# A change to a kernel

A Trainium2 kernel in raw Bass. Each change is traced through the code before it is run; then its result is given, and at the end why.

## The inputs

From the reference program:

~~~python
kernel_name = 'mk_flamingo_gated_d1_seqx_r4_b375f2'
~~~

The reference program's inputs, by name, type and shape:

~~~text
x: float32 [4, 512, 512]
ctx_1024: float32 [4, 512, 256]
g_xattn: float32 [1]
g_ffn: float32 [1]
L0_xattn_in_proj_w: float32 [512, 256]
L0_xattn_conv_w: float32 [512, 4]
L0_xattn_conv_b: float32 [512]
L0_xattn_x_proj_w: float32 [48, 512]
L0_xattn_dt_proj_w: float32 [512, 16]
L0_xattn_dt_proj_b: float32 [512]
L0_xattn_A_log: float32 [512, 16]
L0_xattn_D: float32 [512]
L0_ffn_W1: float32 [7, 512, 512]
L0_ffn_Wg: float32 [7, 512, 512]
L0_ffn_W2: float32 [7, 512, 512]
L0_ffn_Ws1: float32 [512, 512]
L0_ffn_Wsg: float32 [512, 512]
L0_ffn_Ws2: float32 [512, 512]
L0_ffn_gate_w: float32 [512, 7]
L0_ffn_gate_b: float32 [7]
L0_ffn_biases: float32 [7]
~~~

## The kernel

This version passes the check below. Parts that the changes do not touch are left out, as marked.

~~~python
from contextlib import ExitStack
import concourse.bass as bass
from concourse import mybir
F32 = mybir.dt.float32
F32R = mybir.dt.float32r
ALU = mybir.AluOpType
ACT = mybir.ActivationFunctionType
AX_X = mybir.AxisListType.X
P = 128
NAMES = ["x", "ctxT", "g_xattn", "g_ffn", "in_wT", "conv_w", "conv_b", "xproj_wT", "dt_wT", "dt_b", "A_log", "D",
         "W1", "Wg", "W2", "Ws1", "Wsg", "Ws2", "gate_w", "gate_b", "biases", "ident", "earlier"]
def gated_block(nc, t, out):
    NB, L, DI = t["x"].shape
    DM = t["ctxT"].shape[1]
    NE = t["W1"].shape[0]
    DS = t["A_log"].shape[1]
    DC = t["conv_w"].shape[1]
    DR = t["dt_wT"].shape[0] // 5
    XP = 5 * DR
    XC = 3 * DR
    DRP = XP
    TOP_K = 3
    EPS = 1e-5
    T = DI // P
    KM = DM // P
    STEPS = NE + 1
    assert L == DI and t["W1"].shape[1:] == (DI, DI)
    assert DS == 16 and DR == 16 and NE == 7 and NB >= 3
    xd_dram = nc.dram_tensor("xd_scratch", (NB, 3 * DS, L), F32, kind="Internal").ap()
    xin_dram = nc.dram_tensor("xin_scratch", (NB, P, T, L), F32, kind="Internal").ap()
    split_dram = nc.dram_tensor("split_scratch", (STEPS, 3, P, T, 2 * DI), F32, kind="Internal").ap()
    with ExitStack() as ctx:
        def sb(name, shape, dt=F32):
            return ctx.enter_context(nc.sbuf_tensor(name, shape, dt))
        def sem(name):
            return ctx.enter_context(nc.semaphore(name))
# ... lines 37 to 57 left out
        earlier = sb("earlier", [P, NE, NE])
# ... lines 59 to 97 left out
        ps_h1 = [ctx.enter_context(nc.psum_tensor(f"ps_h1{i}", [P, L], F32)) for i in range(2)]
        ps_hg = ctx.enter_context(nc.psum_tensor("ps_hg", [P, L], F32))
        ps_y = [ctx.enter_context(nc.psum_tensor(f"ps_y{i}", [P, L], F32)) for i in range(3)]
        ps_mid = [ctx.enter_context(nc.psum_tensor(f"ps_mid{i}", [P, L], F32)) for i in range(2)] + [ps_y[2]]
# ... lines 102 to 181 left out
        RING = len(bc_ld)
# ... lines 183 to 194 left out
        WARM_START, WARM_CONV, WARM_NORM, WARM_UP = 9, 5, 24, 4
        NCONV = 2
        NCONST = 12
        def some(count):
            return not (isinstance(count, int) and count <= 0)
        def half(w, j, low):
            part = w_split[w][:, j, low * DI:(low + 1) * DI]
            return part.rearrange("p (k c) -> p k c", k=T) if w < 2 else part
        block = ctx.enter_context(nc.Block())
        def stage_bank(m, et):
            q = T * (m - 1) + et
            return (ps_y[1 + q % 2], q - 2) if q < T else (ps_y[1], T - 2 if q == T else q - 1)
        def conv_in(m, et):
            return dA[0][:, et, :] if some(m) else conv_ps[et][:]
        def bcast(a, n):
            return a.rearrange("(a n) -> a n", a=1).broadcast_to([P, n])
        FRONT = ["xproj", "init0", "dt0", "init1", "dt1", "ccols", "dt2", "init2", "dt3", "init3", "z0", "z1", "z2", "z3"]
        FIRST_FRONT = ["xproj", "dt0", "dt1", "dt2", "dt3", "ccols", "z0", "z1", "z2", "z3"]
        NFIRST = len(FIRST_FRONT)
        LATE_FRONT = [name for name in FRONT if not name.startswith("init")]
        COLS = list(range(0, DS - 1, 3)) + [DS - 2]
        ROWS = [n for n in range(DS) if n not in COLS]
        NC = len(COLS)
        MID_TURN = len(FRONT) + T * DS + T // 2 + 2
        LATE_TURN = len(LATE_FRONT) + T * (len(ROWS) + 1) + T // 2 + 2
        def late(m):
            return not (isinstance(m, int) and m <= 1)
        def turns(b):
            return MID_TURN // 2 + LATE_TURN // 2 * (b - 1) if late(b + 1) else 0
        FIRST_BANKS = [p % 2 for p in range(NFIRST)] + [q % 3 for q in range(T * DS)] + [i % 2 for i in range(T // 2)]
        MID_FIRST = [FIRST_BANKS.count(bank) for bank in range(2)]
        assert NFIRST % 2 == 0 and MID_TURN % 2 == 0 and LATE_TURN % 2 == 0
        def mid(m, place):
            if not some(m):
                bank = FIRST_BANKS[place]
                return bank, FIRST_BANKS[:place].count(bank)
            return place % 2, 1 + place // 2 + MID_FIRST[place % 2] + turns(m - 1)
        def taken(m, place):
            bank, before = mid(m, place)
            return mid_read[bank], before + 1
        def mid_router(b, place):
            return place, MID_FIRST[place] + turns(b)
        def front_names(m):
            return LATE_FRONT if late(m) else FRONT if some(m) else FIRST_FRONT
        def front_place(m, name):
            return front_names(m).index(name)
        def sum_place(m, n, i):
            if not late(m):
                return len(front_names(m)) + T * n + i
            return len(front_names(m)) + T * ROWS.index(n) + i
        def cols_place(m, i):
            return sum_place(m, DS - 1, i) + T
        def column_place(m, i):
            return len(front_names(m)) + T * (len(ROWS) + 1 if late(m) else DS) + i
        @block.sync
        def _(sp):
# ... lines 251 to 259 left out
            def load_ctx(m):
                into, loaded = (next_ctxT, next_ctx_ld) if m % 2 else (ctxT[:], ctx_ld)
                if m > 1:
                    sp.wait_ge(inproj_done, T * (m - 1))
                sp.dma_start(into, t["ctxT"][bass.ds(m, 1)].rearrange("a (k p) l -> p (a k) l", p=P)).then_inc(loaded, 16)
            def load_xin(m):
                sp.wait_ge(scan_done, 2 * (DS * m - 1))
                sp.dma_start(dA[0][:], xin_dram[bass.ds(m, 1)].rearrange("a p t l -> p (a t) l")).then_inc(xin_ld, 16)
            def load_x(m):
                if some(m):
                    sp.wait_ge(scan_done, 2 * DS * m)
                sp.dma_start(dA[1][:], t["x"][bass.ds(m, 1)].rearrange("a (i p) d -> p (a i) d", p=P)).then_inc(xz_ld, 16)
            def load_x_rows(m):
                sp.wait_ge(da_ready, T * DS * (m + 1))
                sp.dma_start(x_rows[:], t["x"][bass.ds(m, 1)].rearrange("a (i p) d -> p (a i) d", p=P)).then_inc(xres_ld, 16)
            def store_xd(m):
                sp.wait_ge(*taken(m, front_place(m, "xproj")))
                count = 3 * DS if late(m) else DS
                sp.dma_start(xd_dram[bass.ds(m, 1)].rearrange("a r l -> (a r) l")[0:count], xdbl[DR:DR + count, :]).then_inc(xd_st, 16)
            def load_b(m, n):
                if n < RING:
                    sp.wait_ge(xd_st, 16 * (m + 1))
                else:
                    sp.wait_ge(bmul_done, 2 * (DS * m + n - RING + 1))
                src = xd_dram[bass.ds(m, 1)][:, bass.ds(n, 1), :].rearrange("a r l -> (a r) l").broadcast_to([P, L])
                sp.dma_start(b_all[n % RING][:], src).then_inc(bc_ld[n % RING], 16)
            def load_c(m, k):
                used = NC * (m - 2) + k
                if used < 2:
                    sp.wait_ge(wgl, T * STEPS)
                    sp.wait_ge(xd_st, 16 * (m + 1))
                elif k < 2:
                    sp.wait_ge(xd_st, 16 * (m + 1))
                if used >= 2:
# ... lines 294 to 296 left out
            def load_matrix(w, name, hi, lo, step, e):
                if some(step):
                    sp.wait_ge(hi, T * step)
                    sp.wait_ge(lo, T * step)
                src = t[name] if e is None else t[name][bass.ds(e, 1)].rearrange("a d h -> (a d) h")
                sp.dma_start(w_raw[w][:], src.rearrange("(k p) h -> p k h", p=P)).then_inc(raw_ld[w], 16)
            def load_up(step, e):
                load_matrix(0, "Ws1" if e is None else "W1", w1h, w1l, step, e)
                load_matrix(1, "Wsg" if e is None else "Wg", wgh, wgl, step, e)
            def load_down(step, e):
                load_matrix(2, "Ws2" if e is None else "W2", w2h, w2l, step, e)
            def store_part(w, step, j):
                hi, lo = ((w1h, w1l), (wgh, wgl), (w2h, w2l))[w]
                sp.wait_ge(hi, T * step + j + 1)
                sp.wait_ge(lo, T * step + j + 1)
                dst = split_dram[bass.ds(step, 1)][:, w, :, j, :].rearrange("a p c -> (a p) c")
                sp.dma_start(dst, w_split[w][:, j, :].bitcast(F32)).then_inc(split_st[w][j], 16)
            def store_up(step, tiles=range(T)):
                for j in tiles:
                    store_part(0, step, j)
                    store_part(1, step, j)
            def store_down(step):
                for j in range(T):
                    store_part(2, step, j)
            def fetch_part(w, b, e, j):
                step = STEPS * b + e
                if w == 0:
                    sp.wait_ge(h1_done, T * (step - 1) + j + 1)
                elif w == 1:
                    sp.wait_ge(hg_done, T * (step - 1) + j + 1)
                elif j == 0:
                    sp.wait_ge(y_done, T * step)
                sp.wait_ge(split_st[w][j], 16 * STEPS)
                src = split_dram[bass.ds(e, 1)][:, w, :, j, :].rearrange("a p c -> (a p) c")
                sp.dma_start(w_split[w][:, j, :].bitcast(F32), src).then_inc(split_ld[w][j], 16)
            def fetch_up(b, e, tiles=range(T)):
                for j in tiles:
                    fetch_part(0, b, e, j)
                    fetch_part(1, b, e, j)
            def fetch_down(b, e):
                for j in range(T):
                    fetch_part(2, b, e, j)
# ... lines 339 to 433 left out
        def _(pe):
            def three_passes(out_, lhs, rhs, sides, first, last):
                for q, (a, c) in enumerate(sides):
                    mm = pe.matmul(out_, lhs[a], rhs[c], start=first and q == 0, stop=last and q == len(sides) - 1)
                return mm
            def keep_warm(count, bank):
                for _ in range(count):
                    pe.matmul(bank[:], gw[:, 0, :], gw[:].rearrange("p k e -> p (k e)"),
                              start=True, stop=True).then_inc(warm, 1)
            def in_proj(m, et, part=range(KM)):
# ... lines 444 to 446 left out
                else:
                    bank, before = stage_bank(m, et)
                    if before >= 0 and 0 in part:
                        pe.wait_ge(in_staged, before + 1)
                    if et == 0 and 0 in part:
                        if m % 2:
                            pe.wait_ge(next_ctx_ld, 16 * ((m + 1) // 2))
# ... lines 454 to 460 left out
            def mid_free(bank, before):
                if some(before):
                    pe.wait_ge(mid_read[bank], before)
            def front(m, *names):
                for name in names:
# ... lines 466 to 468 left out
                    if kind == "xproj":
                        for et in range(T):
                            pe.wait_ge(u_ready, T * m + et + 1)
                            mm = pe.matmul(ps[0:XP, :], xproj_w[:, et, :], u[:, et, :], start=et == 0, stop=et == T - 1)
                    elif kind == "init":
                        for et in range(T):
                            pe.wait_ge(ud_ready, T * (m - 1) + et + 1)
                            mm = pe.transpose(ps[:, et * P:(et + 1) * P], st[0][:, et, i * P:(i + 1) * P], ident[:])
                    elif kind == "dt":
                        pe.wait_ge(dt_low, m + 1)
                        mm = pe.matmul(ps[:], dt_w[:, i * P:(i + 1) * P], dt_x[:], start=True, stop=True)
                    elif kind == "ccols":
                        pe.wait_ge(*taken(m, front_place(m, "xproj")))
                        for i in range(T):
# ... lines 483 to 488 left out
            def first_init(i):
                for et in range(T):
                    mm = pe.matmul(first_y[i][:, et * P:(et + 1) * P], u[:, et, i * P:(i + 1) * P], diag_D[:, et, :],
                                   start=et == 0, stop=False)
                mm.then_inc(init_done, 1)
            def first_add(n, i):
                pe.wait_ge(*taken(0, sum_place(0, n, i)))
                pe.matmul(first_y[i][:], ident[:], y_rows[:, i, :], start=False, stop=n == DS - 1).then_inc(first_sum, 1)
            def state_to_rows(m, n, i):
                if late(m) and n in COLS:
                    return
                bank, before = mid(m, sum_place(m, n, i))
                pe.wait_ge(scan_done, 2 * (DS * m + n + 1))
                mid_free(bank, before)
                for et in range(T):
                    mm = pe.transpose(ps_mid[bank][:, et * P:(et + 1) * P], st[n % 2][:, et, i * P:(i + 1) * P], ident[:])
                mm.then_inc(mid_done[bank], 1)
            def columns_to_rows(m, i):
                bank, before = mid(m, cols_place(m, i))
                pe.wait_ge(col_added, T * NC * (m - 1))
                mid_free(bank, before)
                for et in range(T):
                    mm = pe.transpose(ps_mid[bank][:, et * P:(et + 1) * P], y_cols[:, et, i * P:(i + 1) * P], ident[:])
                mm.then_inc(mid_done[bank], 1)
            def x2_to_columns(m):
                for i in range(T):
                    pe.wait_ge(x2_ready, T * m + i + 1)
                    if i < T // 2:
                        bank, before = mid(m, column_place(m, i))
                        ps, done = ps_mid[bank], mid_done[bank]
                        mid_free(bank, before)
                    else:
                        ps, done = ps_h1[i % 2], col_done
                        if some(m):
                            pe.wait_ge(t_done, T * STEPS * m)
                    for k in range(T):
                        mm = pe.transpose(ps[:, k * P:(k + 1) * P], st[0][:, i, k * P:(k + 1) * P], ident[:])
                    mm.then_inc(done, 1)
            def router_columns(b):
                bank, before = mid_router(b, 0)
                mid_free(bank, before)
                for k in range(T):
                    mm = three_passes(ps_mid[bank][:], [gw[:, k, :]], [x_hi[:, k, :], x_lo[:, k, :]],
                                      ((0, 0), (0, 1)), k == 0, k == T - 1)
                mm.then_inc(mid_done[bank], 1)
            def router_rows(b):
                bank, before = mid_router(b, 1)
                pe.wait_ge(mid_read[0], mid_router(b, 0)[1] + 1)
                mid_free(bank, before)
                for i in range(T):
                    mm = pe.transpose(ps_mid[bank][:, i * P:(i + 1) * P], xdbl[:, i * P:(i + 1) * P], ident[:])
                mm.then_inc(mid_done[bank], 1)
            def weights_ready(w, step, j):
                if isinstance(step, int) and step < STEPS:
                    hi, lo = ((w1h, w1l), (wgh, wgl), (w2h, w2l))[w]
                    pe.wait_ge(hi, T * step + j + 1)
                    pe.wait_ge(lo, T * step + j + 1)
                else:
                    pe.wait_ge(split_ld[w][j], 16 * (step - STEPS + 1))
            def up(step, j):
                weights_ready(0, step, j)
                if j >= 2:
                    pe.wait_ge(t_done, T * step + j - 1)
                product(ps_h1[j % 2], 0, j).then_inc(h1_done, 1)
            def gate(step, j):
                weights_ready(1, step, j)
                if j >= 1:
                    pe.wait_ge(h_made, T * step + j)
                product(ps_hg, 1, j).then_inc(hg_done, 1)
            def first_up():
                weights_ready(0, 0, 0)
                pe.wait_ge(xh_ready, T)
                pe.wait_ge(col_read, 1)
                for k in range(T):
                    three_passes(ps_h1[0][:], [half(0, 0, low)[:, k, :] for low in (0, 1)], [x_hi[:, k, :]],
                                 ((0, 0), (1, 0)), k == 0, False)
                pe.wait_ge(col_read, T // 2)
                for k in range(T):
                    mm = pe.matmul(ps_h1[0][:], half(0, 0, 0)[:, k, :], x_lo[:, k, :], start=False, stop=k == T - 1)
                mm.then_inc(h1_done, 1)
            def product(ps, w, j):
                for k in range(T):
                    mm = three_passes(ps[:], [half(w, j, low)[:, k, :] for low in (0, 1)],
                                      [x_hi[:, k, :], x_lo[:, k, :]], ((0, 0), (0, 1), (1, 0)), k == 0, k == T - 1)
                return mm
            def down_high(step, tiles):
                for j in range(T):
                    pe.wait_ge(hh_ready, T * step + j + 1)
                    weights_ready(2, step, j)
                    for i in tiles:
                        three_passes(ps_y[i % 3][:], [h_hi[:, j, i * P:(i + 1) * P]], [half(2, j, 0), half(2, j, 1)],
                                     ((0, 0), (0, 1)), j == 0, False)
            def down_low(step, tiles):
                for i in tiles:
                    for j in range(T):
                        pe.wait_ge(hl_ready, T * step + j + 1)
                        mm = pe.matmul(ps_y[i % 3][:], h_lo[:, j, i * P:(i + 1) * P], half(2, j, 0),
                                       start=False, stop=j == T - 1)
                    mm.then_inc(y_done, 1)
            def step_(step, between=lambda g: None, before_down=None):
                for j in range(T):
                    if j or some(step):
                        up(step, j)
                    else:
                        first_up()
                    between(2 * j)
                    gate(step, j)
                    between(2 * j + 1)
                if some(step):
                    pe.wait_ge(acc_done, T * step)
                down_high(step, (0, 1))
                between(2 * T)
                down_low(step, (0, 1))
                between(2 * T + 1)
                down_high(step, (2,))
                down_low(step, (2,))
                between(2 * T + 2)
                pe.wait_ge(acc_done, T * step + 1)
                down_high(step, (3,))
                down_low(step, (3,))
                between(2 * T + 3)
            def shared_step(b, m=None):
                def between(g):
                    if g == 1:
                        router_columns(b)
                    if g == 3:
                        router_rows(b)
                    if m is not None:
                        names = {5: ("xproj", "init0"), 6: ("dt0", "init1"), 7: ("dt1", "ccols"), 8: ("dt2", "init2"),
                                 9: ("dt3", "init3"), 10: ("z0", "z1")}.get(g, ())
                        if not late(m):
                            names = {7: ("dt1",), 8: ("ccols", "dt2", "init2")}.get(g, names)
                        front(m, *[name for name in names if name in front_names(m)])
                if some(b):
                    pe.wait_ge(col_read, T // 2 * (b + 1))
                step_(STEPS * b, between)
            def state_sums(m, first):
                def between(g):
                    n = first + g // T
                    if 0 <= n < DS:
                        state_to_rows(m, n, g % T)
                    if late(m) and first == DS - 1 and g in (T, T + 1):
                        columns_to_rows(m, 2 * (g - T))
                        columns_to_rows(m, 2 * (g - T) + 1)
                    if first == DS - 1 and g == 2 * T + 2:
                        x2_to_columns(m)
                return between
            def batch(b, m):
                shared_step(b, m)
                step_(STEPS * b + 1, lambda g: front(m, *{4: ("z2",), 5: ("z3",)}.get(g, ())))
                for e in range(2, NE):
                    step_(STEPS * b + e, state_sums(m, 3 * (e - 2)))
                step_(STEPS * b + NE, state_sums(m, DS - 1))
            pe.wait_ge(setup_v, 1)
            keep_warm(WARM_START, ps_h1[0])
            pe.wait_ge(in_w_ld, 16)
            pe.wait_ge(ctx_ld, 16)
            for et in range(T):
                in_proj(0, et)
            in_proj(1, 0)
            pe.wait_ge(const_ld, 16 * NCONST)
            keep_warm(WARM_CONV, ps_mid[0])
            front(0, "xproj")
            in_proj(1, 1)
            pe.wait_ge(dt_w_low, 1)
            front(0, "dt0", "dt1", "dt2", "dt3", "ccols")
            pe.wait_ge(diag_made, T)
            for i in range(T):
                first_init(i)
            front(0, "z0", "z1")
            in_proj(1, 2)
            front(0, "z2", "z3")
            in_proj(1, 3)
            for n in range(DS):
                if n == 0:
                    state_to_rows(0, n, 0)
                    state_to_rows(0, n, 1)
                    pe.wait_ge(in_staged, T)
                    state_to_rows(0, n, 2)
                else:
                    for i in range(3):
                        state_to_rows(0, n, i)
                q = n // 2
                if n < DS - 2:
                    in_proj(2 + q // T, q % T, (n % 2,))
                elif n == DS - 2:
                    in_proj(2 + q // T, q % T)
                first_add(n, 0)
                state_to_rows(0, n, 3)
                for i in range(1, T):
                    first_add(n, i)
            pe.wait_ge(in_staged, T * (NB - 1))
            pe.wait_ge(setup_v, 4)
            keep_warm(WARM_NORM, ps_y[1])
            x2_to_columns(0)
            keep_warm(WARM_UP, ps_y[1])
            batch(0, 1)
            with pe.Fori(1, NB - 1) as b:
                batch(b, b + 1)
            shared_step(NB - 1)
            with pe.Fori(1, STEPS) as e:
                step_(STEPS * (NB - 1) + e)
        @block.scalar
        def _(act):
            first = [
                (conv_w[:], t["conv_w"].rearrange("(t p) c -> p t c", p=P)),
                (conv_b[:], t["conv_b"]),
            ]
            small = [
                (xproj_w[:], t["xproj_wT"].rearrange("(t p) c -> p t c", p=P)),
                (dt_raw, t["dt_wT"]),
                (D_col[:], t["D"]),
                (gates[:, 0:1], bcast(t["g_xattn"], 1)),
                (gates[:, 1:2], bcast(t["g_ffn"], 1)),
            ]
            def front_conv(m, tiles=range(T)):
                if some(m):
                    act.wait_ge(bmul_done, 2 * DS * m)
                if some(m):
                    act.wait_ge(xin_ld, 16 * m)
                for et in tiles:
                    if not some(m):
                        act.wait_ge(inproj_done, et + 1)
                    act.activation(u[:, et, :], conv_in(m, et), ACT.Identity, bias=conv_b[:, et:et + 1],
                                   scale=conv_w[:, et, DC - 1:DC]).then_inc(tap0_done, 1)
            def table(func):
                if loads:
                    act.wait_ge(table_in, len(loads))
                loads.append(func)
                act.activation(table_out[:], ones[:], func).then_inc(table_in, 1)
            def front_silu(m, tiles=range(T)):
                for et in tiles:
                    if some(m):
                        act.wait_ge(conv_done, T * (DC - 1) * m + T * (DC - 2) + et + 1)
                    else:
                        act.wait_ge(conv_done, (DC - 1) * (et + 1))
                    act.activation(u[:, et, :], u[:, et, :], ACT.Silu).then_inc(u_ready, 1)
            def front_z(m, tiles):
                if some(m):
                    act.wait_ge(acc_done, T * (STEPS * (m - 1) + 1))
                for i in tiles:
                    bank, before = mid(m, front_place(m, f"z{i}"))
                    act.wait_ge(mid_done[bank], before + 1)
                    act.activation(z2[:, i, :], ps_mid[bank][:], ACT.Silu if some(m) else ACT.Copy).then_inc(mid_read[bank], 1)
            def first_z_silu(tiles):
                for i in tiles:
                    act.wait_ge(*taken(0, front_place(0, f"z{i}")))
                    act.activation(z2[:, i, :], z2[:, i, :], ACT.Silu).then_inc(first_z, 1)
            def scale_u(m):
                into = y_cols if late(m) else st[0]
                if late(m):
                    act.wait_ge(w1l, T * STEPS)
                    act.wait_ge(y_ready, T * m)
                for et in range(T):
                    act.wait_ge(u_ready, T * m + et + 1)
                    act.activation(into[:, et, :], u[:, et, :], ACT.Copy, scale=D_col[:, et:et + 1]).then_inc(ud_ready, 1)
            def front_init(m, i):
                if late(m):
                    return
                if i == 0 and some(m):
                    act.wait_ge(x1_ready, T * m)
                bank, before = mid(m, front_place(m, f"init{i}"))
                act.wait_ge(mid_done[bank], before + 1)
                act.activation(y_rows[:, i, :], ps_mid[bank][:], ACT.Copy).then_inc(mid_read[bank], 1)
            def front_xd(m):
                bank, before = mid(m, front_place(m, "xproj"))
                act.wait_ge(mid_done[bank], before + 1)
                act.activation(dt_x[:], ps_mid[bank][0:XP, :], ACT.Copy).then_inc(dt_high, 1)
                if some(m):
                    act.wait_ge(xd_st, 16 * m)
                act.activation(xdbl[0:XP], ps_mid[bank][0:XP, :], ACT.Copy).then_inc(mid_read[bank], 1)
            def front_ccols(m):
                bank, before = mid(m, front_place(m, "ccols"))
                act.wait_ge(mid_done[bank], before + 1)
                ps = ps_mid[bank][:].rearrange("p (t n) -> p t n", t=T)[:, :, XC:XC + DS]
                act.activation(c_cols[:], ps, ACT.Copy).then_inc(mid_read[bank], 1)
# ... lines 765 to 773 left out
            def front_ln(m, tiles):
                if 0 in tiles:
                    if some(m):
                        act.wait_ge(xh_ready, T * m)
                for et in tiles:
                    act.wait_ge(e_ready, T * m + et + 1)
                    act.activation(st[0][:, et, :], dA[0][:, et, :], ACT.Ln, bias=ones[:, 0:1]).then_inc(ln_ready, 1)
            def decay(m, n, et):
                odd = n % 2
                if et == 0:
                    act.wait_ge(zero_done, 2 * m + 1 + odd)
                if et % 2 == 0 and some(DS * m + n - 1):
                    act.wait_ge(scan_done, 2 * (DS * m + n - 2) + et // 2 + 1)
                act.activation(dA[odd][:, et, 1:L], delta[:, et, 1:L], ACT.Exp,
                               scale=neg_A[:, et, n:n + 1]).then_inc(da_ready, 1)
            def decays(m, first, last):
                for q in range(first, last):
                    if q < T * DS:
                        decay(m, q // T, q % T)
            def first_scale(n, i):
                bank, before = mid(0, sum_place(0, n, i))
                if n:
                    act.wait_ge(first_sum, T * (n - 1) + i + 1)
                act.wait_ge(mid_done[bank], before + 1)
                act.activation(y_rows[:, i, :], ps_mid[bank][:], ACT.Copy, scale=c_cols[:, i, n:n + 1]).then_inc(mid_read[bank], 1)
# ... lines 799 to 817 left out
            def router_exp(b):
                act.wait_ge(r_sub, b + 1)
                act.activation(probs[:], logits[:], ACT.Exp).then_inc(r_exp, 1)
            def router_columns(b):
                bank, before = mid_router(b, 0)
                act.wait_ge(mid_done[bank], before + 1)
                act.wait_ge(xd_st, 16 * (b + 1))
                act.activation(logits_T[:], ps_mid[bank][0:2 * NE, :], ACT.Copy).then_inc(mid_read[bank], 1)
            def router_rows(b):
                bank, before = mid_router(b, 1)
                act.wait_ge(mid_done[bank], before + 1)
                ps = ps_mid[bank][:].rearrange("p (i e) -> p i e", i=T)[:, :, 0:2 * NE]
                act.activation(halves[:], ps, ACT.Copy).then_inc(mid_read[bank], 1)
            def split_hi(step, w, name, j):
                act.wait_ge(raw_ld[w], 16 * (step + 1))
                if some(step):
                    act.wait_ge(split_st[w][j], 16 * step)
                sel = (slice(None), slice(None), slice(j * P, (j + 1) * P)) if w < 2 else (slice(None), j)
                act.activation(half(w, j, 0), w_raw[w][sel], ACT.Copy).then_inc(name, 1)
# ... lines 837 to 852 left out
            def split_down(step, tiles=range(T)):
                for j in tiles:
                    split_hi(step, 2, w2h, j)
            def down(step):
                act.wait_ge(y_done, T * (step + 1))
                split_down(step + 1)
            def first_round(step):
                return isinstance(step, int) and step < STEPS
            def shared_step(b, m=None):
                def between(j):
                    if j == 2 and m is not None:
                        scale_u(m)
                    if j == 3 and m is not None:
                        front_dt(m, 0)
                        front_init(m, 1)
                        router_exp(b)
                def after(j):
                    if j == 0:
                        if m is not None and late(m):
                            front_silu(m)
                        router_columns(b)
                    if j == 1:
                        router_rows(b)
                        if m is not None and not late(m):
                            front_silu(m)
                    if m is None:
# ... lines 879 to 893 left out
            def routed_step(step, after=None, between=None):
                up(step, between, first_round(step + 1), after)
                if first_round(step + 1):
                    down(step)
            def batch(b, m):
# ... lines 899 to 907 left out
                def second(j):
                    if j == 0:
                        table(ACT.Exp)
                        decays(m, ahead, ahead + T)
                        table(ACT.Silu)
                def third(j):
                    if j == T - 1 and ahead + T < T * DS:
                        table(ACT.Exp)
                        decays(m, ahead + T, ahead + 3 * T)
                        table(ACT.Silu)
# ... lines 918 to 924 left out
                for e in range(2, NE):
                    ahead = T * (3 * (e - 2) + 2)
                    routed_step(STEPS * b + e, third, second)
                routed_step(STEPS * b + NE, lambda j: front_conv(m + 1) if j == T - 1 and m + 1 < NB else None)
                x_high(m)
            def store_out(b):
                act.wait_ge(acc_done, T * STEPS * (b + 1))
                act.dma_start(out[bass.ds(b, 1)].rearrange("a (i p) d -> p (a i) d", p=P), acc[:]).then_inc(out_st, 16)
            loads = []
            act.dma_start(in_w[:], t["in_wT"].rearrange("(k p) e -> p k e", p=P)).then_inc(in_w_ld, 16)
            for dst, src in first:
                act.dma_start(dst, src).then_inc(conv_ld, 16)
            for dst, src in small:
# ... lines 938 to 965 left out
            for n in range(DS):
                decays(0, T * (n + 2), T * (n + 2) + 2)
                for i in range(T):
                    if n == DS - 2 and i == T - 1:
                        stage(NB - 1, T - 1)
                    first_scale(n, i)
# ... lines 972 to 974 left out
                q = n // 2
                if n % 2 and n < DS - 2:
                    stage(2 + q // T, q % T)
                if n == DS - 3:
                    table(ACT.Silu)
                if n == DS - 2:
                    first_z_silu((0, 1))
                if n == DS - 1:
                    first_z_silu((2, 3))
            for b in range(NB - 1):
                batch(b, b + 1)
            store_out(NB - 2)
            shared_step(NB - 1)
            router_exp(NB - 1)
            table(ACT.Silu)
            with act.Fori(1, STEPS) as e:
                up(STEPS * (NB - 1) + e, split=False)
        @block.vector
        def _(dve):
            def front_conv(m, taps):
                for k in taps:
                    back_ = DC - 1 - k
                    for et in range(T):
                        if k == 0:
                            dve.wait_ge(tap0_done, T * m + et + 1)
                        else:
                            dve.wait_ge(conv_done, T * (DC - 1) * m + T * (k - 1) + et + 1)
                        dve.scalar_tensor_tensor(out=u[:, et, back_:L], in0=conv_in(m, et)[:, 0:L - back_],
                                                 scalar=conv_w[:, et, k:k + 1], in1=u[:, et, back_:L],
                                                 op0=ALU.mult, op1=ALU.add).then_inc(conv_done, 1)
            def first_conv(et):
                for k in range(DC - 1):
                    back_ = DC - 1 - k
                    if k == 0:
                        dve.wait_ge(tap0_done, et + 1)
                    else:
                        dve.wait_ge(conv_done, (DC - 1) * et + k)
                    dve.scalar_tensor_tensor(out=u[:, et, back_:L], in0=conv_in(0, et)[:, 0:L - back_],
                                             scalar=conv_w[:, et, k:k + 1], in1=u[:, et, back_:L],
                                             op0=ALU.mult, op1=ALU.add).then_inc(conv_done, 1)
            def mean_and_var(m, stat_done, var_done):
                dve.wait_ge(stat_done, T * (m + 1))
                dve.memset(pause[:], 0.0)
                for i in range(T):
                    last = dve.bn_aggr(mv[:, i, :], bn[:, i, :])
                last.then_inc(mv_done, 1)
                before = 1 if some(m) else 0
                dve.wait_ge(mv_done, 2 * m + before + (1 if stat_done is zstat else 2))
                dve.tensor_scalar(var_eps[:], mv[:, :, 1], EPS, None, ALU.add).then_inc(var_done, 1)
            def front_z_stats(m, tiles):
                dve.wait_ge(xz_ld, 16 * (m + 1))
                for i in tiles:
                    dve.bn_stats(bn[:, i, :], dA[1][:, i, :]).then_inc(zstat, 1)
            def front_zn(m):
                dve.wait_ge(zrstd, m + 1)
                for i in range(T):
                    dve.tensor_scalar(dA[1][:, i, :], dA[1][:, i, :], mv[:, i, 0:1], rstd[:, i:i + 1],
                                      ALU.subtract, ALU.mult).then_inc(zn_ready, 1)
            def front_zero(m, odd):
                if odd:
                    dve.wait_ge(zero_done, 2 * m + 1)
                    dve.wait_ge(*taken(m, front_place(m, f"z{T - 1}")))
                else:
                    dve.wait_ge(delta_ready, T * (m + 1))
                dve.memset(dA[odd][:, :, 0:1], 0.0).then_inc(zero_done, 1)
            def front_dt_low(m):
                rows = slice(2 * DR, 3 * DR)
                dve.wait_ge(dt_high, m + 1)
                dve.wait_ge(*taken(m, front_place(m, "xproj")))
                dve.tensor_tensor(dt_x[rows], xdbl[rows], dt_x[rows].bitcast(F32), ALU.subtract).then_inc(dt_low, 1)
            def front_carry(m, tiles):
                for et in tiles:
                    dve.wait_ge(e_ready, T * m + et + 1)
                    dve.tensor_scalar(st[1][:, et, :], dA[0][:, et, :], 1.0, None, ALU.add).then_inc(carry1, 1)
                for et in tiles:
                    dve.wait_ge(carry1, T * m + et + 1)
                    dve.scalar_tensor_tensor(out=st[1][:, et, :], in0=st[1][:, et, :], scalar=-1.0, in1=dA[0][:, et, :],
                                             op0=ALU.add, op1=ALU.subtract).then_inc(carry2, 1)
                for et in tiles:
                    dve.wait_ge(carry2, T * m + et + 1)
                    dve.wait_ge(*taken(m, front_place(m, f"dt{et}")))
                    dve.tensor_tensor(delta[:, et, :], delta[:, et, :], st[1][:, et, :], ALU.subtract).then_inc(carry3, 1)
            def front_delta(m):
                for et in range(T):
                    dve.wait_ge(ln_ready, T * m + et + 1)
                    dve.wait_ge(carry3, T * m + et + 1)
                    dve.tensor_tensor(delta[:, et, :], delta[:, et, :], st[0][:, et, :], ALU.add).then_inc(delta_ready, 1)
                front_zero(m, 0)
            def front_du(m):
                dve.wait_ge(delta_ready, T * (m + 1))
                if some(m):
                    dve.wait_ge(*((ud_ready, T * m) if late(m) else taken(m, front_place(m, "init3"))))
                else:
                    dve.wait_ge(init_done, T)
                dve.wait_ge(*taken(m, front_place(m, "xproj")))
                dve.tensor_tensor(u[:], delta[:], u[:], ALU.mult).then_inc(du_ready, 1)
            def bmul(m, n, h):
                N, odd = DS * m + n, n % 2
                two = slice(2 * h, 2 * h + 2)
                if h == 0:
                    dve.wait_ge(bc_ld[odd], 16 * (DS // RING * m + n // RING + 1))
                    dve.wait_ge(du_ready, m + 1)
                if late(m) and n - 2 in COLS:
                    dve.wait_ge(col_added, T * (NC * (m - 2) + COLS.index(n - 2)) + 2 * h + 2)
                dve.tensor_tensor(st[odd][:, two], u[:, two],
                                  b_all[odd][:].rearrange("p (a l) -> p a l", a=1).broadcast_to([P, 2, L]),
                                  ALU.mult).then_inc(bmul_done, 1)
            def scan(m, n, h):
                N, odd = DS * m + n, n % 2
                dve.wait_ge(bmul_done, 2 * N + h + 1)
                dve.wait_ge(da_ready, T * N + 2 * h + 2)
                flat = [v[odd][:, 2 * h:2 * h + 2].rearrange("p t l -> p (t l)") for v in (dA, st)]
                dve.tensor_tensor_scan(flat[1], flat[0], flat[1], 0.0, ALU.mult, ALU.add).then_inc(scan_done, 1)
            def sum_rows(m, n, i):
                if late(m) and n in COLS:
                    return
                bank, before = mid(m, sum_place(m, n, i))
                dve.wait_ge(mid_done[bank], before + 1)
                if late(m) and n == ROWS[0]:
                    dve.tensor_scalar(y_rows[:, i, :], ps_mid[bank][:], c_cols[:, i, n:n + 1], None, ALU.mult).then_inc(mid_read[bank], 1)
                    return
                dve.scalar_tensor_tensor(out=y_rows[:, i, :], in0=ps_mid[bank][:], scalar=c_cols[:, i, n:n + 1],
                                         in1=y_rows[:, i, :], op0=ALU.mult, op1=ALU.add).then_inc(mid_read[bank], 1)
            def add_columns(m, i):
                bank, before = mid(m, sum_place(m, DS - 1, i))
                dve.wait_ge(mid_read[bank], before + 1)
                bank, before = mid(m, cols_place(m, i))
                dve.wait_ge(mid_done[bank], before + 1)
                dve.tensor_tensor(y_rows[:, i, :], y_rows[:, i, :], ps_mid[bank][:], ALU.add).then_inc(mid_read[bank], 1)
            def slot(m, n, r):
                if r == 0:
                    if n >= 2:
                        sum_rows(m, n - 2, T - 1)
                elif 1 <= n <= DS:
                    sum_rows(m, n - 1, r - 1)
                if n < DS:
                    (bmul if r % 2 == 0 else scan)(m, n, r // 2)
            def first_up_low():
                for j in range(T):
                    dve.wait_ge(w1h, j + 1)
                    dve.tensor_tensor(half(0, j, 1), w_raw[0][:, :, j * P:(j + 1) * P], half(0, j, 0).bitcast(F32),
                                      ALU.subtract).then_inc(w1l, 1)
            def first_down_low():
                for j in range(T):
                    dve.wait_ge(w2h, j + 1)
                    dve.tensor_tensor(half(2, j, 1), w_raw[2][:, j], half(2, j, 0).bitcast(F32),
                                      ALU.subtract).then_inc(w2l, 1)
            def first_mean_and_var(h):
                two = slice(2 * h, 2 * h + 2)
                dve.wait_ge(x2stat, 2 * h + 2)
                dve.memset(pause[:], 0.0)
                for i in (2 * h, 2 * h + 1):
                    last = dve.bn_aggr(mv[:, i, :], bn[:, i, :])
                last.then_inc(mv_done, 1)
                dve.wait_ge(mv_done, 2 + h)
                dve.tensor_scalar(var_eps[:, two], mv[:, two, 1], EPS, None, ALU.add).then_inc(first_var, 1)
            def first_x2(h):
                dve.wait_ge(first_rstd, h + 1)
                for i in (2 * h, 2 * h + 1):
                    dve.tensor_scalar(st[0][:, i, :], x1[:, i, :], mv[:, i, 0:1], rstd[:, i:i + 1],
                                      ALU.subtract, ALU.mult).then_inc(x2_ready, 1)
            def first_make_y(i):
                dve.wait_ge(first_z, i + 1)
                dve.wait_ge(first_sum, T * (DS - 1) + i + 1)
                dve.scalar_tensor_tensor(out=y_rows[:, i, :], in0=first_y[i][:], scalar=tgx,
                                         in1=z2[:, i, :], op0=ALU.mult, op1=ALU.mult).then_inc(y_ready, 1)
            def make_y(m, tiles):
                for i in tiles:
                    bank, before = mid(m, cols_place(m, i) if late(m) else sum_place(m, DS - 1, i))
                    dve.wait_ge(mid_read[bank], before + 1)
                    dve.wait_ge(*taken(m, front_place(m, f"z{i}")))
                    dve.scalar_tensor_tensor(out=y_rows[:, i, :], in0=y_rows[:, i, :], scalar=tgx,
                                             in1=z2[:, i, :], op0=ALU.mult, op1=ALU.mult).then_inc(y_ready, 1)
            def residual_add(m, i):
                dve.wait_ge(xres_ld, 16 * (m + 1))
                dve.wait_ge(y_ready, T * m + i + 1)
                dve.tensor_tensor(x1[:, i, :], y_rows[:, i, :], x_rows[:, i, :], ALU.add).then_inc(x1_ready, 1)
            def residual_stats(m, i):
                dve.wait_ge(x1_ready, T * m + i + 1)
                dve.bn_stats(bn[:, i, :], x1[:, i, :]).then_inc(x2stat, 1)
            def residual(m, tiles):
                for i in tiles:
                    residual_add(m, i)
                for i in tiles:
                    residual_stats(m, i)
            def make_x2(m):
                dve.wait_ge(x2rstd, m)
                for i in range(T):
                    dve.tensor_scalar(st[0][:, i, :], x1[:, i, :], mv[:, i, 0:1], rstd[:, i:i + 1],
                                      ALU.subtract, ALU.mult).then_inc(x2_ready, 1)
            def x_low(m):
                for i in range(T):
                    if i < T // 2:
                        bank, before = mid(m, column_place(m, i))
                        ps, read = ps_mid[bank], mid_read[bank]
                    else:
                        ps, read = ps_h1[i % 2], col_read
                    dve.wait_ge(xh_ready, T * m + i + 1)
                    cols = slice(i * P, (i + 1) * P)
                    dve.tensor_tensor(x_lo[:, :, cols], ps[:].rearrange("p (k l) -> p k l", k=T),
                                      x_hi[:, :, cols].bitcast(F32), ALU.subtract).then_inc(read, 1)
            def router(m, part):
                links = 13
                first = 7
                done = [first if part else 0]
                def link(ins):
                    done[0] += 1
                    ins.then_inc(r_chain, 1)
                    dve.wait_ge(r_chain, links * m + done[0])
                def over(v):
                    return v.rearrange("p (t a) -> p t a", a=1).broadcast_to([P, T, NE])
                gb = gate_b[:].rearrange("p (a e) -> p a e", a=1).broadcast_to([P, T, NE])
                bb = biases[:].rearrange("p (a e) -> p a e", a=1).broadcast_to([P, T, NE])
                if part == 0:
                    dve.wait_ge(mid_read[1], mid_router(m, 1)[1] + 1)
                    link(dve.tensor_tensor(logits[:], halves[:, :, 0:NE], halves[:, :, NE:2 * NE], ALU.add))
                    link(dve.tensor_tensor(logits[:], logits[:], gb, ALU.add))
                    link(dve.tensor_reduce(lmax[:], logits[:], AX_X, ALU.max))
                    dve.tensor_tensor(logits[:], logits[:], over(lmax[:]), ALU.subtract).then_inc(r_sub, 1)
                    dve.wait_ge(r_exp, m + 1)
                    link(dve.tensor_reduce(psum_[:], probs[:], AX_X, ALU.add))
                    link(dve.reciprocal(psum_[:], psum_[:]))
                    link(dve.tensor_tensor(probs[:], probs[:], over(psum_[:]), ALU.mult))
                    link(dve.tensor_tensor(biased[:], probs[:], bb, ALU.add))
                    assert done[0] == first
                    return
                mine = biased[:].rearrange("p t (e a) -> p t e a", a=1).broadcast_to([P, T, NE, NE])
                other = biased[:].rearrange("p t (a e) -> p t a e", a=1).broadcast_to([P, T, NE, NE])
                tie = earlier[:].rearrange("p (a e) f -> p a e f", a=1).broadcast_to([P, T, NE, NE])
                for i in range(T):
                    dve.tensor_tensor(eq[:, i], other[:, i], mine[:, i], ALU.is_equal)
                    last = dve.tensor_tensor(gt[:, i], other[:, i], mine[:, i], ALU.is_gt)
                link(last)
                for i in range(T):
                    last = dve.tensor_tensor(eq[:, i], eq[:, i], tie[:, i], ALU.mult)
                link(last)
                link(dve.tensor_tensor(gt, gt, eq, ALU.add))
                link(dve.tensor_reduce(rank[:], gt, AX_X, ALU.add))
                link(dve.scalar_tensor_tensor(out=coef[:], in0=rank[:], scalar=float(TOP_K), in1=probs[:],
                                              op0=ALU.is_lt, op1=ALU.mult))
                link(dve.tensor_reduce(psum_[:], coef[:], AX_X, ALU.add))
                dve.reciprocal(psum_[:], psum_[:]).then_inc(coef_ready, 1)
                dve.wait_ge(coef_ready, 2 * m + 1)
                dve.scalar_tensor_tensor(out=coef[:], in0=coef[:], scalar=tgf, in1=over(psum_[:]),
                                         op0=ALU.mult, op1=ALU.mult).then_inc(coef_ready, 1)
                dve.wait_ge(coef_ready, 2 * m + 2)
                assert done[0] == links
            def step_(step, e, between=lambda p: None):
                def add_out(i):
                    dve.wait_ge(y_done, T * step + i + 1)
                    if e is None:
                        scale, before = tgf, x1
                    else:
                        dve.wait_ge(acc_done, T * step + i)
                        scale, before = coef[:, i, bass.ds(e, 1)], acc
                    dve.scalar_tensor_tensor(out=acc[:, i, :], in0=ps_y[i % 3][:], scalar=scale, in1=before[:, i, :],
                                             op0=ALU.mult, op1=ALU.add).then_inc(acc_done, 1)
                for j in range(T):
                    between(2 * j)
                    dve.wait_ge(t_done, T * step + j + 1)
                    dve.wait_ge(hg_done, T * step + j + 1)
                    dve.tensor_tensor(h_tmp[j % 2][:], h_tmp[j % 2][:], ps_hg[:], ALU.mult).then_inc(h_made, 1)
                    between(2 * j + 1)
                between(2 * T)
                add_out(0)
                between(2 * T + 1)
                add_out(1)
                between(2 * T + 2)
                add_out(2)
                between(2 * T + 3)
                add_out(3)
# ... lines 1246 to 1301 left out
            def batch(b, m):
# ... lines 1303 to 1305 left out
                def shared(p):
                    late = 1 if b == 0 else 0
                    if late and p == late:
                        front_conv(m, range(DC - 2))
                    if p == late:
                        front_conv(m, (DC - 2,))
                    if p == late + 2:
                        front_z_stats(m, range(T))
                    if p == late + 3:
                        mean_and_var(m, zstat, zvar)
                    if p == late + 5:
                        front_zn(m)
                    if p == 7:
# ... lines 1319 to 1328 left out
                def first_routed(p):
                    if p == 3:
                        router(b, 1)
                    if p == 5:
                        front_zero(m, 1)
                    if p >= 2 * T:
                        slot(m, 0, p % T)
                def last(p):
                    if late(m):
                        if p < T:
                            sum_rows(m, DS - 1, p)
                        if p in (T, T + 1):
                            add_columns(m, 2 * (p - T))
                            add_columns(m, 2 * (p - T) + 1)
                    elif p <= T:
                        slot(m, DS + p // T, p % T)
                    if p == T:
# ... lines 1346 to 1373 left out
        def _(pool):
            def power(sem_var, sem_rstd, m):
                pool.wait_ge(sem_var, m + 1 if sem_var is zvar else m)
                pool.tensor_tensor(rstd[:], var_eps[:], minus_half[:], ALU.pow).then_inc(sem_rstd, 1)
            def first_power(h):
                two = slice(2 * h, 2 * h + 2)
                pool.wait_ge(first_var, h + 1)
                pool.tensor_tensor(rstd[:, two], var_eps[:, two], minus_half[:, two], ALU.pow).then_inc(first_rstd, 1)
            def first_gate_low():
                for j in range(T):
                    pool.wait_ge(wgh, j + 1)
                    pool.tensor_tensor(half(1, j, 1), w_raw[1][:, :, j * P:(j + 1) * P], half(1, j, 0).bitcast(F32),
                                       ALU.subtract).then_inc(wgl, 1)
            def split_up(step, j):
                pool.wait_ge(w1h, T * step + j + 1)
                cols = slice(j * P, (j + 1) * P)
                pool.tensor_tensor(half(0, j, 1), w_raw[0][:, :, cols], half(0, j, 0).bitcast(F32),
                                   ALU.subtract).then_inc(w1l, 1)
            def h_low(step, j):
                pool.wait_ge(hh_ready, T * step + j + 1)
                pool.tensor_tensor(h_lo[:, j, :], h_tmp[j % 2][:], h_hi[:, j, :].bitcast(F32),
                                   ALU.subtract).then_inc(hl_ready, 1)
            def split_gate(step, j):
                pool.wait_ge(wgh, T * step + j + 1)
                cols = slice(j * P, (j + 1) * P)
                pool.tensor_tensor(half(1, j, 1), w_raw[1][:, :, cols], half(1, j, 0).bitcast(F32),
                                   ALU.subtract).then_inc(wgl, 1)
            def split_down(step, tiles=range(T)):
                for j in tiles:
                    pool.wait_ge(w2h, T * step + j + 1)
                    pool.tensor_tensor(half(2, j, 1), w_raw[2][:, j], half(2, j, 0).bitcast(F32),
                                       ALU.subtract).then_inc(w2l, 1)
# ... lines 1406 to 1417 left out
            def step_(step, split=False, between=lambda j: None, ahead=lambda j: None):
                for j in range(T):
                    ahead(j)
                    if split:
                        split_up(step + 1, j)
                    h_low(step, j)
                    if split:
                        split_gate(step + 1, j)
                    between(j)
                if split:
                    split_down(step + 1)
            def batch(b, m):
                split = isinstance(b, int) and b == 0
                step_(STEPS * b, split, lambda j: power(zvar, zrstd, m) if j == 1 else None)
                if split:
# ... lines 1433 to 1454 left out
def kernel(**inputs):
# ... lines 1456 to 1460 left out
    def columns(v):
        return v.reshape(-1, P).T
# ... lines 1463 to 1477 left out
    for name in NAMES:
        a = np.ascontiguousarray(arrays[name])
        fed[f"in_{name}_dram"] = a
        args[name] = nc.dram_tensor(f"in_{name}_dram", a.shape, mybir.dt.from_np(a.dtype), kind="ExternalInput").ap()
    out = nc.dram_tensor("out_dram", g["x"].shape, F32, kind="ExternalOutput").ap()
# ... lines 1483 to 1485 left out
~~~

## The check

Each version is built for the chip and then run in the instruction-level simulator with its race detector on. The run must end, and the outputs must be finite and agree with the reference within bounds. A version can fail by a data race, a semaphore race, a deadlock, NaN or inf, wrong values, a read of memory that it has not written, or a refusal by the build. The simulator fills memory that was never written with NaN and refuses most reads of bytes that still belong to an earlier tile.

## Change 1, to the kernel above

~~~diff
--- before.py
+++ after.py
@@ -624,9 +624,10 @@
                 step_(STEPS * b, between)
             def state_sums(m, first):
                 def between(g):
-                    n = first + g // T
+                    at = g - 1 if late(m) and first == DS - 4 else g
+                    n = first + at // T
                     if 0 <= n < DS:
-                        state_to_rows(m, n, g % T)
+                        state_to_rows(m, n, at % T)
                     if late(m) and first == DS - 1 and g in (T, T + 1):
                         columns_to_rows(m, 2 * (g - T))
                         columns_to_rows(m, 2 * (g - T) + 1)
@@ -1102,7 +1103,11 @@
                 dve.wait_ge(mid_done[bank], before + 1)
                 dve.tensor_tensor(y_rows[:, i, :], y_rows[:, i, :], ps_mid[bank][:], ALU.add).then_inc(mid_read[bank], 1)
             def slot(m, n, r):
-                if r == 0:
+                if late(m) and n >= DS - 2:
+                    at = T * (n - (DS - 2)) + r - 2
+                    if 0 <= at < T:
+                        sum_rows(m, DS - 3, at)
+                elif r == 0:
                     if n >= 2:
                         sum_rows(m, n - 2, T - 1)
                 elif 1 <= n <= DS:
~~~

### Trace

1. Hunks.
- `state_sums`: for late `m` and `first == DS - 4`, the turn becomes `at = g - 1`, changing `n` and `i` of `state_to_rows`. It touches `st[n % 2]`, `ps_mid`, `mid_done` and the wait on `mid_read`.
- `slot`: for late `m` and `n >= DS - 2`, the row sums become `sum_rows(m, DS - 3, at)` with `at = T * (n - 14) + r - 2`. It touches `y_rows`, `ps_mid`, `mid_done`, `mid_read`, and the order before `bmul` into `st`.

2. Constants. T = 4 and DS = 16, so `COLS` is 0, 3, 6, 9, 12, 14 and `ROWS` is 1, 2, 4, 5, 7, 8, 10, 11, 13, 15. `late(m)` is true for a loop expression. `batch(0, 1)` has `m` = 1, which is not late. `pe.Fori(1, NB - 1)` runs at least once because `NB >= 3`, so the new branches are emitted and executed.

3. PE turns. `step_` calls `between` with g = 0..11. The `first` values are 0, 3, 6, 9, 12, then 15. Only 12 equals `DS - 4`.
- g = 5..8 gives at = 4..7, n = 13, i = 0..3: the wanted row, one turn later.
- g = 9..11 gives n = 14, which returns because 14 is in `COLS`.
- g = 1..4 gives n = 12, which also returns.
- The last i of row 13 is at g = 8, so none is lost.

4. What does g = 0 emit? `at` = -1, and Python floors: -1 // 4 = -1 and -1 % 4 = 3. Hence n = 11, i = 3. The guard `if 0 <= n < DS:` accepts 11, and 11 is in `ROWS`, so `state_to_rows(m, 11, 3)` is emitted. The preceding step (first = 9) already emitted it at g = 11 (n = 9 + 2, i = 3). It is therefore a second group of four transposes with another `mm.then_inc(mid_done[bank], 1)`.

5. Is the duplicate's PSUM write ordered against the reader? `LATE_FRONT` has 10 names, so `sum_place(m, 11, 3)` = 10 + 4*7 + 3 = 41, bank 1. With B = 1 + `MID_FIRST[1]` + `turns(m - 1)`, before = B + 20. The duplicate waits `mid_read[1] >= B + 20`, exactly what the first copy already passed. The read by `sum_rows(m, 11, 3)` raises it to B + 21, for which the duplicate does not wait. PE may rewrite `ps_mid[1]` while VectorE reads it. The Trainium skill's PSUM page calls a TensorE write and a VectorE access on the same bank and quadrant at once a collision, not an arbitration. The next step's `up(step, 0)` waits for weights and for nothing that follows this particular read: `j >= 2` guards its `t_done` wait.

6. Does the count stay right? After the first copy `mid_done[1]` is B + 21; after the duplicate it is B + 22. `sum_rows(m, 13, 1)` has place 43, before = B + 21, and waits `mid_done[1] >= B + 22`. The duplicate already meets that, so VectorE can read bank 1 before or during the transposes of row 13, i = 1. Later bank 1 waits in that batch also pass one increment early. Since the excess makes waits looser and no `mid_read` increment is lost, this does not make a deadlock.

7. Source side of the duplicate: it reads `st[1][:, et, 3P:4P]` after `scan_done >= 2 * (DS * m + 12)`, met since scan 11. `slot(m, 13, 0)` runs `sum_rows(m, 11, 3)` and then `bmul(m, 13, 0)`, which writes `st[1]`. The sum waits only for the first copy at B + 21. Nothing in `bmul` waits for the duplicate, so this is a second unordered pair.

8. VectorE row sums. n = 14: r = 2, 3 give at = 0, 1. n = 15: r = 0, 1 give at = 2, 3. All four sums of row 13 occur once. The omitted rows 12 and 14 are in `COLS`, so nothing is dropped. Row 15 is summed in `last`'s printed `sum_rows(m, DS - 1, p)`.

9. Does the later sum still protect `st[1]`? Formerly `slot(m, 15, 0)` took `sum_rows(m, 13, 3)` before `bmul(m, 15, 0)`. Now it takes i = 2, place 44, bank 0. The i = 3 transpose is place 45, bank 1, and is awaited only at r = 1. `bmul(m, 15, 0)` waits `bc_ld`, `du_ready`, and `col_added` only if `n - 2 in COLS`; 13 is not. It overwrites `st[1][:, 0:2]`, which that transpose reads for et = 0, 1. This is another data race, independent of the duplicate. The driver of `slot` in the routed steps is left out, but the order within the function is printed.

10. Forecast. The spurious g = 0 turn executes whenever the loop body runs, and its accesses to `ps_mid[1]` and `st[1]` are unordered with VectorE. Wrong values could follow, but the race detector should meet the unordered accesses first. `mid_done` is raised by PE alone, so its excess shows as memory races. A data race is expected.

Verdict before the run: it fails with a data race (chance of passing: 2 in 100).

### Result

The version failed with a data race.

~~~text
PsumBankConflict: PSUM bank conflict (core 0): DVE READ(ps_mid1) and the earlier PE WRITE(ps_mid1) both use PSUM bank 7, partitions 0-31, and nothing orders them: the earlier instruction is PE instruction #2982 and engine DVE is only synchronized with PE instructions through #2966.
Prior Instruction I-5920 :  PE Matmult out=[dt.float32@ps_mid1_set+384:[[512, 128], [1, 128]]] in=[dt.float32@ident_set:[[128, 128], [1, 128]], dt.float32@st1_set+1920:[[2048, 128], [1, 128]]] start_tensor_calc=True stop_tensor_calc=True is_transpose=True tile_size=(128, 128) tile_position=(0, 0)  update:S[mid_done1]++1
Current Instruction I-10368 : DVE TensorScalarPtr wait:S[mid_done1]>=90 out=[dt.float32@y_rows_set+1536:[[2048, 128], [1, 512]]] in=[dt.float32@ps_mid1_set:[[512, 128], [1, 512]], dt.float32@c_cols_set+59:[[64, 128], [1, 1]], dt.float32@y_rows_set+1536:[[2048, 128], [1, 512]]] op0=AluOpType.mult reverse0=False op1=AluOpType.add reverse1=False apply_transpose=False is_tensor_scalar_addr=False is_scalar_tensor_tensor=True is_tensor_tensor_scan=False negate_second_output=False  update:S[mid_read1]++1
~~~

## Trying a fix

Step 4's duplicate is the prior write: `st1_set+1920` is et = 3, i = 3. VectorE's `c_cols_set+59` is row 11, i = 3, whose `mid_done1` wait cannot cover it. A repair must skip negative `at` and, for step 9, hold `bmul(m, 15, 0)` for row 13's last transpose.

~~~diff
--- before.py
+++ after.py
@@ -627,5 +627,5 @@
                     at = g - 1 if late(m) and first == DS - 4 else g
                     n = first + at // T
-                    if 0 <= n < DS:
+                    if at >= 0 and n < DS:
                         state_to_rows(m, n, at % T)
                     if late(m) and first == DS - 1 and g in (T, T + 1):
@@ -1076,4 +1076,7 @@
                     dve.wait_ge(bc_ld[odd], 16 * (DS // RING * m + n // RING + 1))
                     dve.wait_ge(du_ready, m + 1)
+                if late(m) and n == DS - 1 and h == 0:
+                    bank, before = mid(m, sum_place(m, n - 2, T - 1))
+                    dve.wait_ge(mid_done[bank], before + 1)
                 if late(m) and n - 2 in COLS:
                     dve.wait_ge(col_added, T * (NC * (m - 2) + COLS.index(n - 2)) + 2 * h + 2)
~~~

Each transpose group is emitted once, so the `mid_done` counts match the places again. The added wait orders all row 13 reads of `st[1]` before its overwrite. The new risk is a deadlock: place 45 needs the read of place 43, which `slot(m, 14, 3)` issues earlier, and PE reaches g = 8 without `add_out` of that step. The left-out driver likely puts `slot(m, 15, 0)` at p = 8, so a pass is likely. Chance of passing: 90 in 100.

The patched version passed the check.

The pass confirms the two hunks together. Neither was tested alone, so the `bmul` wait for step 9 is not proven by a run, and the patched version was not run on a chip. The guard cures the reported fault, and all of row 13's shifted turns stay. What the added wait gives up is overlap of `bmul(m, 15, 0)` with that row's last transpose, which the original order did not allow either.

## Why change 1 failed

The deciding rule, from the message and the code's waits: a producer group may be emitted once per place, since its wait on `mid_read` covers only earlier readers. Before the change, `first + g // T` and `g % T` with g from 0 up named each turn once. A chip is exposed as well, by the PSUM page of step 5; whether the accesses overlap there was not run.

The trace in hindsight. The forecast was right. Steps 4 and 5 decided it: the floored g = 0 turn repeats row 11, i = 3, and waits only for B + 20. The result settles the `ps_mid1` race. The extra count of step 6, the `st[1]` overwrite of step 7 and the second fault of step 9 were not run separately. Step 6 is right that `mid_done[1]` stands one too high, but its example goes too far. The driver of `slot` is left out; if it puts `slot(m, 15, 0)` at p = 8, as the fix assumes, `slot(m, 14, 3)` falls at p = 7, after VectorE's wait on `hg_done` for j = 3. PE issues that gate product after turn g = 6, so the transposes of row 13, i = 1, are complete before `sum_rows(m, 13, 1)` reads them.

To carry over. When a turn index is shifted by a subtraction inside a guarded schedule, evaluate it at the first turn with Python's floor division and modulo: a guard on the row alone can admit an earlier row's turn again, with an extra increment and no wait for the reader.
